# A change to a kernel

A Trainium2 kernel in Tile for eight cores. Each change is traced through the code before it is run; then its result is given, and at the end why.

## The inputs

From the reference program:

~~~python
kernel_name = 'mk_prb_d1_jaxref_r8_add70f'
~~~

The reference program's inputs, by name, type and shape, before any split over the cores:

~~~text
L0_attn_hidden_states: bfloat16 [4, 1024, 128]
L0_attn_W_q: bfloat16 [128, 128]
L0_attn_W_k: bfloat16 [128, 128]
L0_attn_W_v: bfloat16 [128, 128]
L0_attn_W_b: bfloat16 [128, 4]
L0_attn_conv_w_q: bfloat16 [128, 4]
L0_attn_conv_w_k: bfloat16 [128, 4]
L0_attn_conv_w_v: bfloat16 [128, 4]
L0_attn_fir_short_w: bfloat16 [4, 32, 3]
L0_attn_fir_long_w: bfloat16 [4, 32, 31]
L0_attn_W_fuse1: bfloat16 [512, 256]
L0_attn_b_fuse1: bfloat16 [256]
L0_attn_W_fuse2: bfloat16 [256, 16]
L0_attn_b_fuse2: bfloat16 [16]
L0_attn_others_log_tau: bfloat16 [4]
L0_attn_norm_w: bfloat16 [32]
L0_attn_W_o: bfloat16 [128, 128]
L0_ffn_Wgate: bfloat16 [128, 8]
L0_ffn_bgate: bfloat16 [8]
L0_ffn_W1: bfloat16 [8, 128, 256]
L0_ffn_b1: bfloat16 [8, 256]
L0_ffn_W2: bfloat16 [8, 128, 256]
L0_ffn_b2: bfloat16 [8, 256]
L0_ffn_Wg: bfloat16 [8, 256, 256]
L0_ffn_bg: bfloat16 [8, 256]
L0_ffn_Wl: bfloat16 [8, 256, 256]
L0_ffn_bl: bfloat16 [8, 256]
L0_ffn_W3: bfloat16 [8, 256, 128]
L0_ffn_b3: bfloat16 [8, 128]
~~~

## The kernel

This version passes the check below.

~~~python
import numpy as np
import ml_dtypes
import concourse.bass as bass
import concourse.tile as tile
from concourse import mybir
from concourse.libnrt import PhysicalAddress
from concourse.replica_groups import get_dma_mask_from_physical, logical_to_physical_core_id
BF = mybir.dt.bfloat16
F32 = mybir.dt.float32
ALU = mybir.AluOpType
AF = mybir.ActivationFunctionType
AX = mybir.AxisListType
POOL = mybir.EngineType.Pool
X = "L0_attn_hidden_states"
LEVELS = (2, 4, 8, 16, 32, 64)
HALO = 64
N = 512
def input_shard_spec():
    return {X: (("core_a", "core_b"), "hbm", None)}
def _consts():
    i = np.arange(128)
    r, c = i[:, None], i[None, :]
    blocks = {}
    blocks["ident"] = (r == c) * 1.0
    low = (r == c + 1) & (c % 2 == 0)
    blocks["m2l"] = low * 1.0
    blocks["m2u"] = low.T * 1.0
    for b in LEVELS:
        same = (r // (2 * b)) == (c // (2 * b))
        blocks["mu%d" % b] = (same & ((r // b) % 2 == 0) & ((c // b) % 2 == 1)) * 1.0
    blocks["mA"] = (c >= r) * 1.0
    hb = (r // 32) == (c // 32)
    blocks["bo"] = hb * 1.0
    blocks["bo2"] = hb * 2.0
    blocks["bo32"] = hb / 32.0
    blocks["ones"] = np.ones((128, 128))
    blocks["zero"] = np.zeros((128, 128))
    names = list(blocks)
    arr = np.concatenate([blocks[n] for n in names], axis=1).astype(ml_dtypes.bfloat16)
    return names, np.ascontiguousarray(arr)
def _route(arm, rank):
    me = int(arm) % 128
    base = arm.logical - arm.logical % 8
    phys = logical_to_physical_core_id(base + rank, arm.node_id_4)
    pa = PhysicalAddress.from_phys(phys, node_id=arm.node_id_4)
    return dict(pid=pa.pnc, routing_id=pa.rid, dma_engine_mask=get_dma_mask_from_physical(me, phys))
def kernel(tc, ins, outs):
    nc = tc.nc
    V, S, G, PE, SP = nc.vector, nc.scalar, nc.gpsimd, nc.tensor, nc.sync
    I = {k[3:]: v for k, v in ins.items()}
    x = ins[X]
    out = outs[0]
    names, arr = _consts()
    NCONST = arr.shape[1]
    cdram = nc.inline_tensor(arr, name="kconsts")
    from contextlib import ExitStack
    es = ExitStack()
    with es:
        cp = es.enter_context(tc.tile_pool(name="cp", bufs=1))
        wp = es.enter_context(tc.tile_pool(name="wp", bufs=2))
        psA = es.enter_context(tc.tile_pool(name="psA", bufs=4, space=bass.MemoryType.PSUM))
        psF = es.enter_context(tc.tile_pool(name="psF", bufs=3, space=bass.MemoryType.PSUM))
        psO = es.enter_context(tc.tile_pool(name="psO", bufs=1, space=bass.MemoryType.PSUM))
        dp = es.enter_context(tc.tile_pool(name="dp", bufs=1, space=bass.MemoryType.DRAM))
        def ct(name, shape, dt=BF):
            return cp.tile(shape, dt, name=name)
        def pa(dt=F32):
            return psA.tile([128, 512], dt, name="pa", tag="pa")
        def py_():
            return pa()[:, 0:256]
        def pf(dt=F32):
            return psF.tile([128, 512], dt, name="pf", tag="pf")
        x_h = ct("x_h", [HALO, 128])
        x_snd = ct("x_snd", [HALO, 128])
        recvS = ct("recvS", [128, 128])
        recv = ct("recv", [128, 8, 512])
        out_sb = ct("out_sb", [128, 4, 128])
        x_tm = ct("x_tm", [128, 4, 128])
        SP.dma_start(out=x_tm[:], in_=x[0].rearrange("(p t) d -> p t d", t=4))
        S.dma_start(out=x_snd[:], in_=x[0, 512 - HALO:512, :])
        wz = ct("wz", [128, 512])
        V.memset(wz[:].bitcast(F32), 0.0)
        G.memset(x_h[:].bitcast(F32), 0.0)
        G.memset(recvS[:].bitcast(F32), 0.0)
        G.memset(recv[:, 0:3].bitcast(F32), 0.0)
        V.memset(recv[:, 3:8].bitcast(F32), 0.0)
        ccm = es.enter_context(tc.collective(replica_groups=[list(range(8))], shared_outs=[x_h[:], recvS[:], recv[:]], sems=3))
        semH, semS, semO = ccm.sems
        S.preload_act_table_set("natural_log_exp_and_others")
        po = psO.tile([128, 512], F32, name="po", tag="po")
        for i in range(11):
            PE.matmul(po[:], lhsT=wz[:, 0:128], rhs=wz[:], start=True, stop=True)
        epsb = ct("epsb", [128, 4], F32)
        for i, v in enumerate((1e-5, 2e-6, 1e-6, 0.0)):
            V.memset(epsb[:, i:i + 1], v)
        def rsqrt(dst, src, ei, tmp):
            n = src.shape[0]
            S.activation(tmp, src, AF.Ln, bias=epsb[0:n, ei:ei + 1])
            return S.activation(dst, tmp, AF.Exp, scale=-0.5)
        cb = ct("cb", [128, NCONST])
        idt = ct("idt", [128, 128])
        SP.dma_start(out=idt[:], in_=cdram[:, 0:128])
        C = {n: cb[:, i * 128:(i + 1) * 128] for i, n in enumerate(names)}
        ident = idt[:]
        C["ident"] = ident
        wqkv = ct("wqkv", [128, 3, 128])
        cw = ct("cw", [128, 3, 512])
        ld = ((0, "attn_W_q", "attn_conv_w_q"), (1, "attn_W_k", "attn_conv_w_k"), (2, "attn_W_v", "attn_conv_w_v"))
        for i, w, c in (ld[1], ld[0], ld[2]):
            SP.dma_start(out=wqkv[:, i, :], in_=I[w][:, :])
            SP.dma_start(out=cw[:, i, :], in_=I[c][:, :].rearrange("c j -> (c j)").partition_broadcast(128))
            if i == 1:
                SP.dma_start(out=cb[:], in_=cdram[:, :])
        wb = ct("wb", [128, 4])
        SP.dma_start(out=wb[:], in_=I["attn_W_b"][:, :])
        wgate = ct("wgate", [128, 8])
        SP.dma_start(out=wgate[:], in_=I["ffn_Wgate"][:, :])
        bgate = ct("bgate", [128, 8])
        SP.dma_start(out=bgate[:], in_=I["ffn_bgate"][:].partition_broadcast(128))
        fsw = ct("fsw", [128, 3])
        flw = ct("flw", [128, 31])
        SP.dma_start(out=fsw[:], in_=I["attn_fir_short_w"][:, :, :].rearrange("h c j -> (h c) j"))
        SP.dma_start(out=flw[:], in_=I["attn_fir_long_w"][:, :, :].rearrange("h c j -> (h c) j"))
        W1 = ct("W1", [128, 8, 256])
        W2 = ct("W2", [128, 8, 256])
        Wg = ct("Wg", [128, 8, 2, 256])
        Wl = ct("Wl", [128, 8, 2, 256])
        W3 = ct("W3", [128, 8, 2, 128])
        b3 = ct("b3", [8, 128])
        wf1 = ct("wf1", [128, 4, 256])
        wf2 = ct("wf2", [128, 2, 16])
        bf2 = ct("bf2", [128, 16])
        ltau = ct("ltau", [128, 4])
        nw = ct("nw", [128, 1])
        wo = ct("wo", [128, 128])
        brow = ct("brow", [66, 128])
        def load_ffn(lo, hi):
            SP.dma_start(out=W1[:, lo:hi], in_=I["ffn_W1"][lo:hi].rearrange("e h f -> h e f"))
            SP.dma_start(out=W2[:, lo:hi], in_=I["ffn_W2"][lo:hi].rearrange("e h f -> h e f"))
            for Wt, n in ((Wg, "Wg"), (Wl, "Wl"), (W3, "W3")):
                SP.dma_start(out=Wt[:, lo:hi].rearrange("h e k f -> h (e k) f"), in_=I["ffn_" + n][lo:hi].rearrange("e (k h) f -> h (e k) f", h=128))
        for i, n in enumerate(("b1", "b2", "bg", "bl")):
            SP.dma_start(out=brow[16 * i:16 * i + 16, :], in_=I["ffn_" + n][:, :].rearrange("e (k f) -> (e k) f", f=128))
        SP.dma_start(out=brow[64:66, :], in_=I["attn_b_fuse1"][:].rearrange("(k f) -> k f", f=128))
        SP.dma_start(out=ltau[:], in_=I["attn_others_log_tau"][:].partition_broadcast(128))
        load_ffn(0, 2)
        SP.dma_start(out=wf1[:], in_=I["attn_W_fuse1"][:, :].rearrange("(k p) f -> p k f", p=128))
        SP.dma_start(out=wf2[:], in_=I["attn_W_fuse2"][:, :].rearrange("(k p) f -> p k f", p=128))
        SP.dma_start(out=bf2[:], in_=I["attn_b_fuse2"][:].partition_broadcast(128))
        load_ffn(2, 5)
        for h in range(4):
            SP.dma_start(out=nw[32 * h:32 * h + 32, :], in_=I["attn_norm_w"][:].rearrange("(c o) -> c o", o=1))
        SP.dma_start(out=wo[:], in_=I["attn_W_o"][:, :])
        SP.dma_start(out=b3[:], in_=I["ffn_b3"][:, :])
        load_ffn(5, 8)
        for arm in tc.SwitchCoreId([POOL], n=128):
            rank = arm.logical % 8
            if rank % 2 == 0:
                ccm.remote_dma(x_h[:], x_snd[:], remote_sem=semH, **_route(arm, rank + 1))
            else:
                src = logical_to_physical_core_id(arm.logical - 1, arm.node_id_4)
                ne = bin(get_dma_mask_from_physical(src, int(arm) % 128)).count("1")
                ccm.wait_inc(semH, ne, acquire=[x_h[:]])
        hp = tc.high_priority(offset=1000000)
        hp.__enter__()
        st = ct("st", [128, 5, 6], F32)
        mv = ct("mv", [128, 5, 2], F32)
        rstd = ct("rstd", [128, 5], F32)
        for t in range(4):
            V.bn_stats(st[:, t], x_tm[:, t, :])
            V.bn_aggr(mv[:, t], st[:, t])
        lnv = ct("lnv", [128, 5], F32)
        rsqrt(rstd[:, 0:4], mv[:, 0:4, 1], 0, lnv[:, 0:4])
        xn = ct("xn", [128, 5, 128])
        for t in range(4):
            V.tensor_scalar(xn[:, t], x_tm[:, t, :], mv[:, t, 0:1], rstd[:, t:t + 1], ALU.subtract, ALU.mult)
        wf = ct("wf", [128, 3, 4, 128])
        for i in (1, 0, 2):
            G.tensor_mul(wf[:, i], wqkv[:, i, :].unsqueeze(1).to_broadcast([128, 4, 128]),
                         cw[:, i, :].rearrange("p (c j) -> p j c", j=4))
        hst = V.bn_stats(st[0:HALO, 4], x_h[:])
        V.bn_aggr(mv[0:HALO, 4], st[0:HALO, 4])
        hexp = rsqrt(rstd[0:HALO, 4:5], mv[0:HALO, 4:5, 1], 0, lnv[0:HALO, 4:5])
        with tc.issue_after(hexp.ins):
            spre = S.preload_act_table_set("silu_and_others")
        V.tensor_scalar(xn[0:HALO, 4], x_h[:], mv[0:HALO, 4, 0:1], rstd[0:HALO, 4:5], ALU.subtract, ALU.mult)
        xnT = ct("xnT", [128, HALO + N])
        xT = ct("xT", [128, N])
        px = pf(BF)
        for t in range(4):
            PE.transpose(px[:, t * 128:(t + 1) * 128], x_tm[:, t], ident)
        S.copy(xT[:].rearrange("d (p t) -> d t p", t=4), px[:].rearrange("d (t p) -> d t p", t=4))
        pn = pa(BF)
        for t in range(4):
            PE.transpose(pn[:, t * 128:(t + 1) * 128], xn[:, t], ident)
        xd = xnT[:, HALO:].rearrange("d (p t) -> d t p", t=4)
        V.tensor_copy(xd[:, 0:2], pn[:, 0:256].rearrange("d (t p) -> d t p", t=2))
        S.copy(xd[:, 2:4], pn[:, 256:512].rearrange("d (t p) -> d t p", t=2))
        for i in range(5):
            PE.matmul(po[:], lhsT=xn[:, 3], rhs=wz[:], start=True, stop=True)
        ph = pa(BF)
        PE.transpose(ph[:, 0:HALO], xn[0:HALO, 4], ident[0:HALO, 0:HALO])
        V.tensor_copy(xnT[:, 0:HALO], ph[:, 0:HALO])
        xo = xnT[:, HALO:]
        PE.matmul(po[:], lhsT=C["zero"], rhs=xo, start=True, stop=False, skip_group_check=True)
        def tok(ap, t):
            return ap.rearrange("c (p t) -> c t p", t=4)[:, t, :]
        p = pf()
        for t in range(4):
            PE.matmul(p[:, t * 8:(t + 1) * 8], lhsT=tok(xT[:], t), rhs=wgate[:], start=True, stop=True)
        p2 = pf()
        PE.matmul(p2[:, 0:8], lhsT=C["ones"], rhs=wgate[:], start=True, stop=True)
        csg = ct("csg", [128, 8], F32)
        V.tensor_copy(csg[:], p2[:, 0:8])
        bgf = ct("bgf", [128, 8], F32)
        V.tensor_copy(bgf[:], bgate[:])
        gt = ct("gt", [128, 4, 8], F32)
        V.tensor_mul(gt[:], csg[:].unsqueeze(1).to_broadcast([128, 4, 8]), mv[:, 0:4, 0:1].to_broadcast([128, 4, 8]))
        V.tensor_tensor(gt[:], p[:, 0:32].rearrange("p (t e) -> p t e", t=4), gt[:], ALU.subtract)
        V.tensor_mul(gt[:], gt[:], rstd[:, 0:4].unsqueeze(2).to_broadcast([128, 4, 8]))
        V.tensor_add(gt[:], gt[:], bgf[:].unsqueeze(1).to_broadcast([128, 4, 8]))
        m8 = ct("m8", [128, 4, 8], F32)
        for t in range(4):
            V.max(m8[:, t], gt[:, t])
        dd = ct("dd", [128, 4], F32)
        V.tensor_tensor(dd[:], m8[:, :, 0], m8[:, :, 1], ALU.subtract)
        with tc.issue_after(spre.ins):
            S.activation(dd[:], dd[:], AF.Tanh, scale=0.5)
        w2 = ct("w2", [128, 4], F32)
        V.tensor_scalar(w2[:], dd[:], -0.5, 0.5, ALU.mult, ALU.add)
        g1 = ct("g1", [128, 4, 8], F32)
        g2 = ct("g2", [128, 4, 8], F32)
        V.tensor_tensor(g1[:], gt[:], m8[:, :, 0:1].to_broadcast([128, 4, 8]), ALU.is_ge)
        V.tensor_tensor(g2[:], gt[:], m8[:, :, 1:2].to_broadcast([128, 4, 8]), ALU.is_ge)
        V.tensor_mul(g1[:], g1[:], dd[:].unsqueeze(2).to_broadcast([128, 4, 8]))
        V.tensor_mul(g2[:], g2[:], w2[:].unsqueeze(2).to_broadcast([128, 4, 8]))
        comb = ct("comb", [128, 4, 8])
        V.tensor_add(comb[:], g1[:], g2[:])
        bT = ct("bT", [128, 66], F32)
        p = pf(BF)
        PE.transpose(p[:, 0:66], brow[:], ident[0:66, 0:66])
        V.tensor_copy(bT[:], p[:, 0:66])
        Uo = ct("Uo", [128, 6, 4, 4, 128])
        zer = [G.memset(Uo[:, li].bitcast(F32), 0.0) for li in range(6)]
        Yb = ct("Yb", [128, 5, 4, 4, 128])
        zer += [G.memset(Yb[:, li].bitcast(F32), 0.0) for li in range(5)]
        for z in zer:
            tc.add_manual_dep(z.ins, hst.ins.name, mybir.DependencyInfo(mybir.DependencyClass.Sync, mybir.DependencyReason.DATA))
        kT = ct("kT", [128, N])
        qT = ct("qT", [128, N])
        vT = ct("vT", [128, 32 + N])
        def proj(i, dst, mk=pa):
            p = mk()
            for j in (3, 2, 1, 0):
                PE.matmul(p[:, 3 - j:], lhsT=wf[:, i, j], rhs=xnT[:, HALO:HALO - 3 + j + N], start=(j == 3), stop=False, skip_group_check=True)
            for j in (2, 1, 0):
                PE.matmul(p[:, 0:3 - j], lhsT=wf[:, i, j], rhs=xnT[:, HALO - 3 + j:HALO], start=False, stop=(j == 0), skip_group_check=True)
            return S.activation(dst, p[:], AF.Silu)
        sqk = ct("sqk", [128, N])
        sqq = ct("sqq", [128, N])
        kp = ct("kp", [128, N])
        qn = ct("qn", [128, N])
        vp = ct("vp", [128, N])
        rk = ct("rk", [128, N])
        rq = ct("rq", [128, N])
        sb = ct("sb", [128, N])
        thb = ct("thb", [128, N], F32)
        tmp_rk = ct("tmp_rk", [128, N], F32)
        tmp_rq = ct("tmp_rq", [128, N], F32)
        itau = ct("itau", [128, 4], F32)
        wbr = ct("wbr", [128, 4, 32])
        V.tensor_copy(wbr[:], wb[:].unsqueeze(2).to_broadcast([128, 4, 32]))
        proj(1, kT[:])
        V.tensor_mul(sqk[:], kT[:], kT[:])
        qsilu = proj(0, qT[:])
        V.tensor_mul(sqq[:], qT[:], qT[:])
        p = pa()
        PE.matmul(p[:], lhsT=wbr[:].rearrange("p h c -> p (h c)"), rhs=xo, start=True, stop=True)
        with tc.issue_after(qsilu.ins):
            btanh = S.activation(thb[:], p[:], AF.Tanh, scale=0.5)
        with tc.issue_after(btanh.ins):
            pre = S.preload_act_table_set("natural_log_exp_and_others")
        V.tensor_scalar(thb[:], thb[:], 1.0, 1e-18, ALU.add, ALU.max)
        with tc.issue_after(pre.ins):
            p = pa()
            PE.matmul(p[:], lhsT=C["bo2"], rhs=sqk[:], start=True, stop=True)
            rsqrt(rk[:], p[:], 1, tmp_rk[:])
            S.activation(thb[:], thb[:], AF.Ln)
            S.activation(sb[:], thb[:], AF.Exp, scale=0.5)
            p = pa()
            PE.matmul(p[:], lhsT=C["bo"], rhs=sqq[:], start=True, stop=True)
            S.activation(itau[:], ltau[:], AF.Exp, scale=-1.0)
            last_exp = rsqrt(rq[:], p[:], 2, tmp_rq[:])
        V.tensor_mul(rk[:], rk[:], sb[:])
        V.tensor_mul(kp[:], kT[:], rk[:])
        V.tensor_mul(qn[:], qT[:], rq[:])
        TTT = ct("TTT", [128, 4, 1024])
        def Tv(h, w):
            return TTT[:, h, 512 * w:512 * w + 512].rearrange("p (t j) -> p t j", t=4)
        nM = ct("nM", [128, 4, 4, 128])
        AT = ct("AT", [128, 4, 4, 128])
        def bct(ap):
            return ap.unsqueeze(1).to_broadcast([128, 4, ap.shape[-1]])
        def halves(ap, b, which):
            return ap.rearrange("p t (n two b) -> p t n two b", two=2, b=b)[:, :, :, which, :]
        def mask_half(ap, b, which):
            m = ap.rearrange("p (n two b) -> p n two b", two=2, b=b)[:, :, which, :]
            return m.unsqueeze(1).to_broadcast([128, 4, 128 // (2 * b), b])
        i2 = names.index("m2l")
        m2lu = cb[:, i2 * 128:(i2 + 2) * 128]
        for h in range(4):
            hs = slice(32 * h, 32 * h + 32)
            p = pa()
            for t in range(4):
                ts = slice(128 * t, 128 * t + 128)
                PE.matmul(p[:, ts], lhsT=kp[hs, ts], rhs=kp[hs, ts], start=True, stop=True)
            S.activation(nM[:, h].rearrange("p t j -> p (t j)"), p[:], AF.Copy, scale=-1.0)
            V.tensor_mul(TTT[:, h, 0:1024].rearrange("p (w t j) -> p w t j", w=2, t=4),
                         nM[:, h].unsqueeze(1).to_broadcast([128, 2, 4, 128]),
                         m2lu.rearrange("p (w j) -> p w j", w=2).unsqueeze(2).to_broadcast([128, 2, 4, 128]))
            V.tensor_add(TTT[:, h, 0:1024].rearrange("p (n j) -> p n j", n=8), TTT[:, h, 0:1024].rearrange("p (n j) -> p n j", n=8),
                         ident.unsqueeze(1).to_broadcast([128, 8, 128]))
            for li, b in enumerate(LEVELS[:2]):
                V.tensor_mul(halves(Uo[:, li, h], b, 1), halves(nM[:, h], b, 1), mask_half(C["mu%d" % b], b, 1))
        for li, b in enumerate(LEVELS):
            if li >= 2:
                for h in range(4):
                    G.tensor_mul(halves(Uo[:, li, h], b, 1), halves(nM[:, h], b, 1), mask_half(C["mu%d" % b], b, 1))
        with tc.issue_after(last_exp.ins):
            proj(2, vT[:, 32:], pf)
            p = pf()
            for j in range(4):
                PE.matmul(p[:, 0:32], lhsT=wf[:, 2, j], rhs=xnT[:, HALO - 35 + j:HALO - 3 + j], start=(j == 0), stop=(j == 3))
            vsilu = S.activation(vT[:, 0:32], p[:, 0:32], AF.Silu)
        V.tensor_mul(vp[:], vT[:, 32:], sb[:])
        B = ct("B", [128, 4, 4, 64])
        for src, o in ((kp, 32), (vp, 0)):
            p = pf(BF)
            for t in range(4):
                PE.transpose(p[:, t * 128:(t + 1) * 128], src[:, t * 128:(t + 1) * 128], ident)
            S.copy(B[:, :, :, o:o + 32], p[:].rearrange("p (t h d) -> p t h d", t=4, h=4))
        Kt = ct("Kt", [128, 4, 128])
        G.tensor_copy(Kt[:].rearrange("p t (h d) -> p t h d", h=4), B[:, :, :, 32:64])
        hp.__exit__(None, None, None)
        def bias(i, e, f):
            c = 16 * i + 2 * e + f
            return bT[:, c:c + 1]
        zz = {}
        ss = {}
        def pick(late):
            return pa() if late else pf()
        def ffn_x(e, late=False):
            z = wp.tile([128, 2, N], BF, name="z")
            zz[e] = z
            for f in range(2):
                fsl = slice(f * 128, (f + 1) * 128)
                p1 = pick(late)
                PE.matmul(p1[:], lhsT=W1[:, e, fsl], rhs=xo, start=True, stop=True)
                x1 = wp.tile([128, N], BF, name="x1")
                S.activation(x1[:], p1[:], AF.Identity, bias=bias(0, e, f))
                p2 = pick(late)
                PE.matmul(p2[:], lhsT=W2[:, e, fsl], rhs=xo, start=True, stop=True)
                V.scalar_tensor_tensor(z[:, f], p2[:], bias(1, e, f), x1[:], ALU.add, ALU.mult)
        def ffn_g(e, after, late=False):
            z = zz[e]
            for f in range(2):
                fsl = slice(f * 128, (f + 1) * 128)
                p1 = pf()
                for k in range(2):
                    PE.matmul(p1[:], lhsT=Wg[:, e, k, fsl], rhs=z[:, k], start=(k == 0), stop=(k == 1))
                sg = wp.tile([128, N], BF, name="sg")
                with tc.issue_after(after.ins):
                    act = S.activation(sg[:], p1[:], AF.Silu, bias=bias(2, e, f))
                sc = wp.tile([128, N], BF, name="sc", bufs=4)
                (V if e == 7 else G).tensor_mul(sc[:], sg[:], cbc[:, e])
                ss[e, f] = sc
            return act
        def ffn_l(e, late=False):
            z = zz[e]
            oo = wp.tile([128, 2, N], BF, name="oo")
            for f in range(2):
                fsl = slice(f * 128, (f + 1) * 128)
                p2 = pick(late)
                for k in range(2):
                    PE.matmul(p2[:], lhsT=Wl[:, e, k, fsl], rhs=z[:, k], start=(k == 0), stop=(k == 1))
                V.scalar_tensor_tensor(oo[:, f], p2[:], bias(3, e, f), ss[e, f][:], ALU.add, ALU.mult)
            for t in range(4):
                for f in range(2):
                    PE.matmul(po[:, t * 128:(t + 1) * 128], lhsT=tok(oo[:, f], t), rhs=W3[:, e, f], start=False, stop=False, skip_group_check=True)
        EA, EB = 3, 5
        ffn_x(0)
        hp = tc.high_priority(offset=1000000)
        hp.__enter__()
        combT = ct("combT", [8, N])
        p = pf(BF)
        for t in range(4):
            PE.transpose(p[0:8, t * 128:(t + 1) * 128], comb[:, t], ident)
        V.tensor_copy(combT[:].rearrange("e (p t) -> e t p", t=4), p[0:8, :].rearrange("e (t p) -> e t p", t=4))
        cdr = dp.tile([8, N], BF, name="cdr")
        SP.dma_start(out=cdr[:, :], in_=combT[:])
        cbc = ct("cbc", [128, 8, N])
        SP.dma_start(out=cbc[:], in_=cdr[:, :].partition_broadcast(128))
        for t in range(4):
            PE.matmul(po[:, t * 128:(t + 1) * 128], lhsT=tok(combT[:], t), rhs=b3[:], start=False, stop=False, skip_group_check=True)
        hp.__exit__(None, None, None)
        for h in range(4):
            hs = slice(32 * h, 32 * h + 32)
            p = pf()
            for t in range(4):
                ts = slice(128 * t, 128 * t + 128)
                PE.matmul(p[:, ts], lhsT=kp[hs, ts], rhs=qn[hs, ts], start=True, stop=True)
            ATr = wp.tile([128, N], BF, name="ATr", bufs=4)
            S.copy(ATr[:], p[:])
            G.tensor_mul(AT[:, h], ATr[:].rearrange("p (t j) -> p t j", t=4), bct(C["mA"]))
        dg = ct("dg", [128, 34, 128])
        for lo, n, w in [(31, 3, fsw)] + [(j, min(4, 31 - j), flw[:, j:31]) for j in range(0, 31, 4)]:
            V.tensor_mul(dg[:, lo:lo + n], ident.unsqueeze(1).to_broadcast([128, n, 128]),
                         w[:, 0:n].unsqueeze(2).to_broadcast([128, n, 128]))
        fl = ct("fl", [128, N])
        fs = ct("fs", [128, N])
        p = pf()
        for j in range(3):
            PE.matmul(p[:], lhsT=dg[:, 31 + j], rhs=vT[:, 32 - 2 + j:32 - 2 + j + N], start=(j == 0), stop=(j == 2))
        S.copy(fs[:], p[:])
        p = pf()
        for j in range(31):
            PE.matmul(p[:], lhsT=dg[:, j], rhs=vT[:, 2 + j:2 + j + N], start=(j == 0), stop=(j == 30))
        S.copy(fl[:], p[:])
        for e in range(EA):
            last_silu = ffn_g(e, last_exp)
            if e + 1 < EA:
                ffn_x(e + 1)
            ffn_l(e)
        hp = tc.high_priority(offset=1000000)
        hp.__enter__()
        def two(ap, b, which):
            return ap.rearrange("p (n two b) -> p n two b", two=2, b=b)[:, :, which, :]
        def mg_y(li, h):
            b = LEVELS[li]
            py = py_()
            yv = py.rearrange("p (t n b) -> p t n b", t=4, b=b)
            for t in range(4):
                PE.matmul(yv[:, t], lhsT=Uo[:, li, h, t], rhs=two(Tv(h, 0)[:, t], b, 0), start=True, stop=True)
            S.copy(halves(Yb[:, li, h], b, 0), yv)
        def mg_z(li, h):
            b = LEVELS[li]
            last = b == 32
            Y = Yb[:, li, h]
            pz = pa()
            pv = pz[:].rearrange("p (w t n b) -> p w t n b", w=2, t=4, b=b)
            for t in range(4):
                if not last:
                    if h % 2 == 0:
                        PE.matmul(pv[:, 0, t], lhsT=ident, rhs=two(Tv(h, 0)[:, t], b, 0), start=True, stop=False)
                    PE.matmul(pv[:, 0, t], lhsT=Tv(h, 1)[:, t], rhs=two(Y[:, t], b, 0), start=(h % 2 == 1), stop=True)
                PE.matmul(pv[:, 1, t], lhsT=Y[:, t], rhs=two(Tv(h, 1)[:, t], b, 1), start=True, stop=True)
            V.tensor_add(halves(Tv(h, 1), b, 1), halves(Tv(h, 1), b, 1), pv[:, 1])
            if not last:
                if h % 2 == 0:
                    S.copy(halves(Tv(h, 0), b, 0), pv[:, 0])
                else:
                    V.tensor_add(halves(Tv(h, 0), b, 0), halves(Tv(h, 0), b, 0), pv[:, 0])
        units = [(li, h) for li in range(5) for h in range(4)]
        mg_y(*units[0])
        for i in range(len(units)):
            if i + 1 < len(units):
                mg_y(*units[i + 1])
            mg_z(*units[i])
        Ysb = ct("Ysb", [128, 4, 4, 64])
        R = ct("R", [128, 4, 4, 64])
        Ud = ct("Ud", [128, 4, 128])
        Wn = ct("Wn", [128, 4, 128])
        def uw_y(h):
            py = py_()
            pv = py.rearrange("p (t d) -> p t d", t=4)
            for t in range(4):
                PE.matmul(pv[:, t], lhsT=Tv(h, 1)[:, t], rhs=B[:, t, h], start=True, stop=True)
            S.copy(Ysb[:, h], pv)
        def uw_z(h):
            pz = pa()
            zv = pz[:, 0:256].rearrange("p (t d) -> p t d", t=4)
            for t in range(4):
                PE.matmul(zv[:, t], lhsT=Uo[:, 5, h, t], rhs=Ysb[:, h, t], start=True, stop=True)
            V.tensor_add(R[:, h], B[:, :, h], zv)
        def uw_u(h):
            hs = slice(32 * h, 32 * h + 32)
            pu = pa()
            uv = pu[:, 0:256].rearrange("p (t d) -> p t d", t=4)
            for t in range(4):
                PE.matmul(uv[:, t], lhsT=Tv(h, 1)[:, t], rhs=R[:, h, t], start=True, stop=True)
            V.tensor_copy(Ud[:, :, hs], uv[:, :, 0:32])
            S.activation(Wn[:, :, hs], uv[:, :, 32:64], AF.Copy, scale=-1.0)
        uw_y(0)
        for h in range(4):
            if h + 1 < 4:
                uw_y(h + 1)
            uw_z(h)
            if h:
                uw_u(h - 1)
        uw_u(3)
        Gt = ct("Gt", [128, 4, 128])
        Nt = ct("Nt", [128, 4, 128])
        p = pa()
        for t in range(4):
            PE.matmul(p[:, t * 128:(t + 1) * 128], lhsT=Wn[:, t], rhs=Kt[:, t], start=True, stop=False)
            PE.matmul(p[:, t * 128:(t + 1) * 128], lhsT=ident, rhs=ident, start=False, stop=True)
        V.tensor_mul(Gt[:], p[:].rearrange("p (t j) -> p t j", t=4), bct(C["bo"]))
        p = pa()
        for t in range(4):
            PE.matmul(p[:, t * 128:(t + 1) * 128], lhsT=Kt[:, t], rhs=Ud[:, t], start=True, stop=True)
        V.tensor_mul(Nt[:], p[:].rearrange("p (t j) -> p t j", t=4), bct(C["bo"]))
        SPt = [None]
        xs = ct("SP1", [128, 256])
        p = pa()
        PE.matmul(p[:, 0:128], lhsT=Gt[:, 0], rhs=ident, start=True, stop=True)
        S.copy(xs[:, 128:256], p[:, 0:128])
        V.tensor_copy(xs[:, 0:128], Nt[:, 0])
        SPt.append(xs)
        for t in range(1, 4):
            w = 256 if t < 3 else 128
            xs2 = ct("SP%d" % (t + 1), [128, 256])
            p = pa()
            PE.matmul(p[:, 0:w], lhsT=Gt[:, t], rhs=SPt[t][:, 0:w], start=True, stop=True)
            V.tensor_add(xs2[:, 0:128], p[:, 0:128], Nt[:, t])
            if t < 3:
                S.copy(xs2[:, 128:256], p[:, 128:256])
            SPt.append(xs2)
        Send = SPt[4][:, 0:128]
        for arm in tc.SwitchCoreId([POOL], n=128):
            rank = arm.logical % 8
            if rank % 2 == 0:
                r = _route(arm, rank + 1)
                ccm.remote_dma(recvS[:], Send, remote_sem=semS, **r)
            else:
                src = logical_to_physical_core_id(arm.logical - 1, arm.node_id_4)
                ne = bin(get_dma_mask_from_physical(src, int(arm) % 128)).count("1")
                ccm.wait_inc(semS, ne, acquire=[recvS[:]])
        qt = ct("qt", [128, N])
        p = pa()
        for t in range(4):
            for h in range(4):
                PE.matmul(p[32 * h:32 * h + 32, t * 128:(t + 1) * 128], lhsT=Wn[:, t, 32 * h:32 * h + 32], rhs=AT[:, h, t], start=True, stop=True, tile_position=(0, 32 * h))
        V.tensor_add(qt[:], qn[:], p[:])
        qp = ct("qp", [128, N])
        V.tensor_copy(qp[:, 0:128], qt[:, 0:128])
        p = pa()
        for t in range(1, 4):
            PE.matmul(p[:, t * 128:(t + 1) * 128], lhsT=SPt[t][:, 128:256], rhs=qt[:, t * 128:(t + 1) * 128], start=True, stop=True)
        S.copy(qp[:, 128:512], p[:, 128:512])
        pd = pa()
        PE.matmul(pd[:], lhsT=C["zero"], rhs=qn[:], start=True, stop=False, skip_group_check=True)
        for t in range(4):
            ts = slice(128 * t, 128 * t + 128)
            for h in range(4):
                PE.matmul(pd[32 * h:32 * h + 32, ts], lhsT=Ud[:, t, 32 * h:32 * h + 32], rhs=AT[:, h, t], start=False, stop=False, tile_position=(0, 32 * h), skip_group_check=True)
            if t:
                PE.matmul(pd[:, ts], lhsT=SPt[t][:, 0:128], rhs=qt[:, ts], start=False, stop=False, skip_group_check=True)
        PE.matmul(pd[:], lhsT=recvS[:], rhs=qp[:], start=False, stop=True, skip_group_check=True)
        dT = ct("dT", [128, N])
        S.activation(dT[:], pd[:], AF.Copy, scale=float(2.0 ** -0.5))
        hid = ct("hid", [128, 2, N])
        for f in range(2):
            p = pa()
            for k, r in enumerate((xo, fs[:], fl[:], dT[:])):
                PE.matmul(p[:], lhsT=wf1[:, k, f * 128:(f + 1) * 128], rhs=r, start=(k == 0), stop=(k == 3))
            with tc.issue_after(last_silu.ins):
                gel = S.activation(hid[:, f], p[:], AF.Gelu, bias=bT[:, 64 + f:65 + f])
        p = pa()
        for t in range(4):
            for f in range(2):
                PE.matmul(p[:, t * 16:(t + 1) * 16], lhsT=hid[:, f, t * 128:(t + 1) * 128], rhs=wf2[:, f], start=(f == 0), stop=(f == 1))
        lg = ct("lg", [128, 4, 4, 4], F32)
        V.tensor_add(lg[:].rearrange("p t h j -> p t (h j)"), p[:, 0:64].rearrange("p (t c) -> p t c", t=4), bct(bf2[:]))
        zt = ct("zt", [128, 16, 4], F32)
        lgv = lg[:].rearrange("p t h j -> p (t h) j")
        V.tensor_mul(zt[:, :, 0:3].rearrange("p (t h) j -> p t h j", t=4), lg[:, :, :, 0:3],
                     itau[:].unsqueeze(1).unsqueeze(3).to_broadcast([128, 4, 4, 3]))
        mx = ct("mx", [128, 16], F32)
        V.tensor_reduce(mx[:], zt[:, :, 0:3], axis=AX.X, op=ALU.max)
        V.tensor_tensor(zt[:, :, 0:3], zt[:, :, 0:3], mx[:].unsqueeze(2).to_broadcast([128, 16, 3]), ALU.subtract)
        V.tensor_copy(zt[:, :, 3:4], lgv[:, :, 3:4])
        th = ct("th", [128, 16, 4], F32)
        S.activation(th[:], zt[:], AF.Tanh, scale=0.5)
        den = ct("den", [128, 16, 3], F32)
        ex = ct("ex", [128, 16, 3], F32)
        V.tensor_scalar(den[:], th[:, :, 0:3], -1.0, 1.0, ALU.mult, ALU.add)
        V.reciprocal(den[:], den[:])
        V.scalar_tensor_tensor(ex[:], th[:, :, 0:3], 1.0, den[:], ALU.add, ALU.mult)
        sm = ct("sm", [128, 16], F32)
        V.tensor_reduce(sm[:], ex[:], axis=AX.X, op=ALU.add)
        pr = ct("pr", [128, 16], F32)
        V.tensor_scalar(pr[:], th[:, :, 3], 0.5, 0.5, ALU.mult, ALU.add)
        pv_ = ct("pv_", [128, 16], F32)
        V.tensor_scalar(pv_[:], pr[:], 0.09, 0.9, ALU.mult, ALU.add)
        V.tensor_mul(pv_[:], pv_[:], pr[:])
        wgt = ct("wgt", [128, 16], F32)
        V.tensor_scalar(wgt[:], pv_[:], -1.0, 1.0, ALU.mult, ALU.add)
        V.reciprocal(sm[:], sm[:])
        V.tensor_mul(wgt[:], wgt[:], sm[:])
        pp = ct("pp", [128, 16, 4])
        V.tensor_mul(pp[:, :, 0:3], ex[:], wgt[:].unsqueeze(2).to_broadcast([128, 16, 3]))
        V.tensor_copy(pp[:, :, 3], pv_[:])
        ppr = ct("ppr", [128, 4, 4, 4, 32])
        for j in range(4):
            V.tensor_copy(ppr[:, j].rearrange("p t h c -> p (t h) c"), pp[:, :, j].unsqueeze(2).to_broadcast([128, 16, 32]))
        acc = ct("acc", [128, 4, N])
        for j, src in enumerate((fs[:], fl[:], dT[:], vT[:, 32:])):
            p = pa()
            for t in range(4):
                PE.matmul(p[:, t * 128:(t + 1) * 128], lhsT=ppr[:, j, t].rearrange("p h c -> p (h c)"), rhs=ident, start=True, stop=True)
            V.tensor_mul(acc[:, j], src, p[:])
        o = ct("o", [128, N])
        V.tensor_add(acc[:, 0], acc[:, 0], acc[:, 1])
        V.tensor_add(acc[:, 2], acc[:, 2], acc[:, 3])
        V.tensor_add(o[:], acc[:, 0], acc[:, 2])
        osq = ct("osq", [128, N])
        V.tensor_mul(osq[:], o[:], o[:])
        p = pa()
        for t in range(4):
            PE.matmul(p[:, 4 * t:4 * t + 4], lhsT=osq[:, t * 128:(t + 1) * 128], rhs=C["bo32"].rearrange("p (h c) -> p h c", c=32)[:, :, 0], start=True, stop=True)
        ms = ct("ms", [128, 16], F32)
        V.tensor_scalar(ms[:], p[:, 0:16], 1e-5, None, ALU.add)
        I32 = mybir.dt.int32
        ni = ct("ni", [128, 16], I32)
        ny = ct("ny", [128, 16], I32)
        na = ct("na", [128, 16], F32)
        nb = ct("nb", [128, 16], F32)
        V.tensor_single_scalar(ni[:], ms[:].bitcast(I32), 1, ALU.logical_shift_right)
        V.tensor_scalar(ny[:], ni[:], -1.0, 1597463007.0, ALU.mult, ALU.add)
        yc = ny[:].bitcast(F32)
        rms = ct("rms", [128, 16])
        for k in range(3):
            V.tensor_mul(na[:], yc, yc)
            V.scalar_tensor_tensor(nb[:], na[:], -0.5, ms[:], ALU.mult, ALU.mult)
            dst = rms[:] if k == 2 else yc
            V.scalar_tensor_tensor(dst, nb[:], 1.5, yc, ALU.add, ALU.mult)
        rmsr = ct("rmsr", [128, 16, 32])
        V.tensor_copy(rmsr[:], rms[:].unsqueeze(2).to_broadcast([128, 16, 32]))
        orn = pa()
        for t in range(4):
            PE.matmul(orn[:, t * 128:(t + 1) * 128], lhsT=rmsr[:, 4 * t:4 * t + 4].rearrange("p h c -> p (h c)"), rhs=ident, start=True, stop=True)
        on = ct("on", [128, N])
        V.tensor_mul(on[:], o[:], orn[:])
        hp.__exit__(None, None, None)
        nwf = ct("nwf", [128, 1], F32)
        V.tensor_copy(nwf[:], nw[:])
        won = ct("won", [128, 128])
        V.tensor_scalar(won[:], wo[:], nwf[:], None, ALU.mult)
        ffn_x(EA)
        for e in range(EA, 8):
            ffn_g(e, gel)
            if e + 1 < 8:
                ffn_x(e + 1, e >= EB)
            ffn_l(e, e >= EB)
        for t in range(4):
            PE.matmul(po[:, t * 128:(t + 1) * 128], lhsT=tok(on[:], t), rhs=won[:], start=False, stop=(t == 3), skip_group_check=True)
        V.tensor_add(out_sb[:].rearrange("p t d -> p (t d)"), x_tm[:].rearrange("p t d -> p (t d)"), po[:])
        for arm in tc.SwitchCoreId([POOL], n=128):
            rank = arm.logical % 8
            if rank:
                ccm.remote_dma(recv[:, rank, :], out_sb[:].rearrange("p t d -> p (t d)"), remote_sem=semO, **_route(arm, 0))
            else:
                tot = 0
                for r in range(1, 8):
                    src = logical_to_physical_core_id(arm.logical + r, arm.node_id_4)
                    tot += bin(get_dma_mask_from_physical(src, int(arm) % 128)).count("1")
                ccm.wait_inc(semO, tot, acquire=[recv[:]])
        of = out[:, :, :].rearrange("b s d -> (b s) d").rearrange("(r p t) d -> p r (t d)", r=8, t=4)
        SP.dma_start(out=of[:, 0, :], in_=out_sb[:].rearrange("p t d -> p (t d)"))
        SP.dma_start(out=of[:, 1:8, :], in_=recv[:, 1:8, :])
~~~

## The check

Each version is built for the chip and then run in the instruction-level simulator with its race detector on. The run must end, and the outputs must be finite and agree with the reference within bounds. A version can fail by a data race, a semaphore race, a deadlock, NaN or inf, wrong values, a read of memory that it has not written, or a refusal by the build. The simulator fills memory that was never written with NaN and refuses most reads of bytes that still belong to an earlier tile. Tile gives a tile its slot at its first write; tiles of one tag take their slots in the order in which the code first writes them, while other ready work may be reordered; a deadlock over slots is found when the kernel is built.

## Change 1, to the kernel above

~~~diff
--- before.py
+++ after.py
@@ -33,6 +33,7 @@
     blocks["bo"] = hb * 1.0
     blocks["bo2"] = hb * 2.0
     blocks["bo32"] = hb / 32.0
+    blocks["rep"] = (r % 32 == c % 32) * 1.0
     blocks["ones"] = np.ones((128, 128))
     blocks["zero"] = np.zeros((128, 128))
     names = list(blocks)
@@ -248,7 +249,8 @@
             tc.add_manual_dep(z.ins, hst.ins.name, mybir.DependencyInfo(mybir.DependencyClass.Sync, mybir.DependencyReason.DATA))
         kT = ct("kT", [128, N])
         qT = ct("qT", [128, N])
-        vT = ct("vT", [128, 32 + N])
+        VW = 32 + N + 4
+        vT = ct("vT", [128, VW])
         def proj(i, dst, mk=pa):
             p = mk()
             for j in (3, 2, 1, 0):
@@ -274,10 +276,22 @@
         V.tensor_mul(sqk[:], kT[:], kT[:])
         qsilu = proj(0, qT[:])
         V.tensor_mul(sqq[:], qT[:], qT[:])
-        p = pa()
-        PE.matmul(p[:], lhsT=wbr[:].rearrange("p h c -> p (h c)"), rhs=xo, start=True, stop=True)
-        with tc.issue_after(qsilu.ins):
-            btanh = S.activation(thb[:], p[:], AF.Tanh, scale=0.5)
+        pb = pa()
+        PE.matmul(pb[:], lhsT=wbr[:].rearrange("p h c -> p (h c)"), rhs=xo, start=True, stop=True)
+        V.memset(vT[:, 32 + N:], 0.0)
+        vsilu = proj(2, vT[:, 32:32 + N], pf)
+        p = pf()
+        for j in range(4):
+            PE.matmul(p[:, 0:32], lhsT=wf[:, 2, j], rhs=xnT[:, HALO - 35 + j:HALO - 3 + j], start=(j == 0), stop=(j == 3))
+        with tc.issue_after(vsilu.ins):
+            vsilu = S.activation(vT[:, 0:32], p[:, 0:32], AF.Silu)
+        vdr = dp.tile([128, VW], BF, name="vdr")
+        V4 = ct("V4", [128, 4, VW - 4])
+        SP.dma_start(out=vdr[:, :], in_=vT[:])
+        for k in range(4):
+            SP.dma_start(out=V4[32 * k:32 * k + 32], in_=vdr[:, k:k + VW - 4].rearrange("(h c) u -> c h u", h=4))
+        with tc.issue_after(vsilu.ins):
+            btanh = S.activation(thb[:], pb[:], AF.Tanh, scale=0.5)
         with tc.issue_after(btanh.ins):
             pre = S.preload_act_table_set("natural_log_exp_and_others")
         V.tensor_scalar(thb[:], thb[:], 1.0, 1e-18, ALU.add, ALU.max)
@@ -326,13 +340,7 @@
             if li >= 2:
                 for h in range(4):
                     G.tensor_mul(halves(Uo[:, li, h], b, 1), halves(nM[:, h], b, 1), mask_half(C["mu%d" % b], b, 1))
-        with tc.issue_after(last_exp.ins):
-            proj(2, vT[:, 32:], pf)
-            p = pf()
-            for j in range(4):
-                PE.matmul(p[:, 0:32], lhsT=wf[:, 2, j], rhs=xnT[:, HALO - 35 + j:HALO - 3 + j], start=(j == 0), stop=(j == 3))
-            vsilu = S.activation(vT[:, 0:32], p[:, 0:32], AF.Silu)
-        V.tensor_mul(vp[:], vT[:, 32:], sb[:])
+        V.tensor_mul(vp[:], vT[:, 32:32 + N], sb[:])
         B = ct("B", [128, 4, 4, 64])
         for src, o in ((kp, 32), (vp, 0)):
             p = pf(BF)
@@ -350,7 +358,7 @@
         def pick(late):
             return pa() if late else pf()
         def ffn_x(e, late=False):
-            z = wp.tile([128, 2, N], BF, name="z")
+            z = wp.tile([128, 2, N], BF, name="z", bufs=3)
             zz[e] = z
             for f in range(2):
                 fsl = slice(f * 128, (f + 1) * 128)
@@ -412,24 +420,38 @@
             ATr = wp.tile([128, N], BF, name="ATr", bufs=4)
             S.copy(ATr[:], p[:])
             G.tensor_mul(AT[:, h], ATr[:].rearrange("p (t j) -> p t j", t=4), bct(C["mA"]))
-        dg = ct("dg", [128, 34, 128])
-        for lo, n, w in [(31, 3, fsw)] + [(j, min(4, 31 - j), flw[:, j:31]) for j in range(0, 31, 4)]:
-            V.tensor_mul(dg[:, lo:lo + n], ident.unsqueeze(1).to_broadcast([128, n, 128]),
-                         w[:, 0:n].unsqueeze(2).to_broadcast([128, n, 128]))
+        ffn_x(1)
+        ftap = ct("ftap", [128, 34])
+        V.tensor_copy(ftap[:, 0:31], flw[:])
+        V.tensor_copy(ftap[:, 31:34], fsw[:])
+        wcol = ct("wcol", [128, 4, 9])
+        V.memset(wcol[:], 0.0)
+        p = pf()
+        for h in range(4):
+            hs = slice(32 * h, 32 * h + 32)
+            PE.matmul(p[:, 34 * h:34 * h + 34], lhsT=C["rep"][hs, :], rhs=ftap[hs, :], start=True, stop=True, tile_position=(32 * h, 0))
+        pw = p[:, 0:136].rearrange("p (h j) -> p h j", h=4)
+        for k in range(4):
+            ks = slice(32 * k, 32 * k + 32)
+            n = 8 if k < 3 else 7
+            V.tensor_copy(wcol[ks, :, 0:n], pw[ks, :, k:k + 4 * n - 3:4])
+            if k < 3:
+                V.tensor_copy(wcol[ks, :, 8:9], pw[ks, :, 31 + k:32 + k])
+        wfir = ct("wfir", [128, 36, 32])
+        V.tensor_mul(wfir[:], C["rep"][:, 0:32].unsqueeze(1).to_broadcast([128, 36, 32]),
+                     wcol[:].rearrange("p h g -> p (h g)").unsqueeze(2).to_broadcast([128, 36, 32]))
         fl = ct("fl", [128, N])
         fs = ct("fs", [128, N])
-        p = pf()
-        for j in range(3):
-            PE.matmul(p[:], lhsT=dg[:, 31 + j], rhs=vT[:, 32 - 2 + j:32 - 2 + j + N], start=(j == 0), stop=(j == 2))
-        S.copy(fs[:], p[:])
-        p = pf()
-        for j in range(31):
-            PE.matmul(p[:], lhsT=dg[:, j], rhs=vT[:, 2 + j:2 + j + N], start=(j == 0), stop=(j == 30))
-        S.copy(fl[:], p[:])
+        for dst, gs in ((fs, (8,)), (fl, tuple(range(8)))):
+            p = pf()
+            for g in gs:
+                u = 30 if g == 8 else 2 + 4 * g
+                for h in range(4):
+                    PE.matmul(p[32 * h:32 * h + 32, :], lhsT=wfir[:, 9 * h + g], rhs=V4[:, h, u:u + N], start=(g == gs[0]), stop=(g == gs[-1]), tile_position=(0, 32 * h), skip_group_check=True)
+            S.copy(dst[:], p[:])
         for e in range(EA):
             last_silu = ffn_g(e, last_exp)
-            if e + 1 < EA:
-                ffn_x(e + 1)
+            ffn_x(e + 2)
             ffn_l(e)
         hp = tc.high_priority(offset=1000000)
         hp.__enter__()
@@ -604,7 +626,7 @@
         for j in range(4):
             V.tensor_copy(ppr[:, j].rearrange("p t h c -> p (t h) c"), pp[:, :, j].unsqueeze(2).to_broadcast([128, 16, 32]))
         acc = ct("acc", [128, 4, N])
-        for j, src in enumerate((fs[:], fl[:], dT[:], vT[:, 32:])):
+        for j, src in enumerate((fs[:], fl[:], dT[:], vT[:, 32:32 + N])):
             p = pa()
             for t in range(4):
                 PE.matmul(p[:, t * 128:(t + 1) * 128], lhsT=ppr[:, j, t].rearrange("p h c -> p (h c)"), rhs=ident, start=True, stop=True)
@@ -646,11 +668,10 @@
         V.tensor_copy(nwf[:], nw[:])
         won = ct("won", [128, 128])
         V.tensor_scalar(won[:], wo[:], nwf[:], None, ALU.mult)
-        ffn_x(EA)
         for e in range(EA, 8):
             ffn_g(e, gel)
-            if e + 1 < 8:
-                ffn_x(e + 1, e >= EB)
+            if e + 2 < 8:
+                ffn_x(e + 2, e >= EB)
             ffn_l(e, e >= EB)
         for t in range(4):
             PE.matmul(po[:, t * 128:(t + 1) * 128], lhsT=tok(on[:], t), rhs=won[:], start=False, stop=(t == 3), skip_group_check=True)
~~~

### Trace

1. Hunks in order.
   - `_consts`: block `rep` before `ones`; `cb` goes to 16 blocks, 2048 columns.
   - `vT` widens to `VW` = 548 columns.
   - The beta matmul result is renamed `pb` (tag pa). The v projection moves ahead of `btanh`. A memset of `vT[:, 544:548]`, DRAM tile `vdr`, SBUF tile `V4` [128, 4, 544] and five SP DMAs are new.
   - The old v block after `last_exp` goes, and `vp` reads `vT[:, 32:544]`.
   - `z` gets 3 slots.
   - `dg` is replaced by `ftap`, `wcol`, `wfir`, four row-tiled matmuls into one pf tile, and column-tiled FIR matmuls on `V4`. `ffn_x(1)` moves up and `ffn_x(e + 2)` replaces `ffn_x(e + 1)`.
   - `acc` reads `vT[:, 32:544]`.
   - The tail drops `ffn_x(EA)` and uses `e + 2`.

2. Constants. `C` is built by enumerating `names`, so `ones` and `zero` shift together with their columns. `m2l` and `m2u` stay adjacent and in front. `rep` is 1 where r%32 == c%32, exact in bf16. Closed by `C = {n: cb[:, i * 128:(i + 1) * 128] ...}`.

3. Is every byte of `vT` written before `SP.dma_start(out=vdr[:, :], in_=vT[:])`? Columns 544..547 come from the memset, 32..543 from `proj(2, vT[:, 32:32 + N], pf)`, 0..31 from the second Silu. The second Silu reads `xnT[:, 29+j:61+j]`, which for j = 3 ends at 64, inside the halo. All 548 columns have writers under that name.

4. Activation order: the second v Silu follows the first by `tc.issue_after(vsilu.ins)`; `btanh` follows the second, and `pre` follows `btanh`. `spre` has already asked for the silu set. `last_exp` is no longer needed to order the v work. The chain is k/q/v Silu, Tanh, load, Ln/Exp, with no backward edge. `pb` holds one of four pa slots until `btanh`. The v tiles need pf slots, whose earlier users (`px`, the gate tiles, the `bT` transpose) are released by S or V work that waits for nothing in this chain. No cycle.

5. `V4` load. For k the source is `vdr[:, k:k+544]`; k = 3 ends at 547, the last column. The rearranged source is [32, 4, 544], as is `V4[32k:32k+32]`. The SBUF side steps partitions through dim 0 only; the partition regrouping is on the DRAM side. Thus V4[32k+c, h, u] = vT[32h+c, u+k]. The reads of `vdr` follow its write through a tracked DRAM tile, just as for `cdr`. The Trainium skill's "DMA: Bandwidth & Descriptors" demands a completion wait here, and the dependency on the tile supplies it.

6. FIR indexing. Old long term: weight j times vT at 2+j+n. With j = 4g+k and u = 2+4g, the new term reads column 2+4g+k+n, the same. Last trip: g = 7, u = 30, end 542 against 544. Short: g = 8, u = 30, k = 0..2 gives 30+j+n, the same as 32-2+j+n. `wcol` for k = 0 takes 0:29:4, eight entries; k = 2 takes 2..30; k = 3 takes 3:28:4, seven entries. Entries (k=3, g=7) and (k=3, g=8) remain zero from `V.memset(wcol[:], 0.0)`. The data these zeros multiply reaches vT column 544, which is the zeroed pad, so no NaN enters.

7. `wfir[:, 9h+g]` is a [128, 32] stationary operand, diagonal per k block. The output is `p[32h:32h+32]` at `tile_position=(0, 32h)`, which agrees with the start partition. `start` clears only the quadrant written, so four groups in different quadrants of one bank are independent. These are column tiles with all 128 rows, allowed together in one bank.

8. The tap replication is different:
   `PE.matmul(p[:, 34 * h:34 * h + 34], lhsT=C["rep"][hs, :], rhs=ftap[hs, :], start=True, stop=True, tile_position=(32 * h, 0))`.
   Arithmetic first: row m, column 34h+j receives ftap[32h + m%32, j], which is the wanted value, and 4·34 = 136 columns fit the bank. The later `start=True` clears bits, not data, and each group is one matmul, so no sum is lost.

9. Can those four matmuls overlap? h = 0 uses array rows 0..31, h = 1 rows 32..63, h = 2 rows 64..95, h = 3 rows 96..127. All write partitions 0..127, hence all four quadrants, of the same pf bank. Disjoint columns do not separate them: "PSUM — Partial Sum Buffer" in the Trainium skill states that two TensorE writes from different row tiles of one tiling mode into one bank × quadrant collide, with the error at four or more fp32 columns, and here there are 34. Its tensor engine page has different row groups running concurrently, start to start about 4 ns apart. Queue order gives in-order completion but not exclusion. The only dependency between the four is same-engine queue order; no instruction of another engine stands between them by dependence, and no semaphore is taken. Elsewhere in the code, `lhsT=kp[hs, ts]` changes row tile only along with a new `pa()` or `pf()` tile per h, so one bank never sees two row tiles. The suspicion stays open and becomes a finding: a bank conflict.

10. FFN rotation. Before the loop, z0 and z1 exist. e = 0: g(0), x(2), l(0); e = 1: x(3) takes z0's slot after l(0); e = 2: x(4). Tail: e = 3 makes 5, e = 4 makes 6, e = 5 makes 7. At most three `z` are live against 3 slots. `oo`, `sg`, `x1` and `sc` keep their patterns. Every expert 0..7 is made once before `zz[e]` is read. Weights 2..4 come from `load_ffn(2, 5)`.

11. Space per partition, each tile padded to 32 B. Loads through `brow`: 52096. Through `bT`: 59872. `Uo`, `Yb`: 104928. Through `wbr`, with `vT` at 1120: 122720. `V4`: 127072. Through `Kt`: 146528. `combT`, `cbc`: 155744. `ftap` 96, `wcol` 96, `wfir` 2304: 158240. Through `hid`: 175648. Through `won`: 190176. Pool wp: z 6144, x1 2048, sg 2048, sc 4096, oo 4096, ATr 4096, together 22528. Total 212704 against about 212,800, leaving about 100 B. The former total was 212224. It fits on the printed tiles, though barely.

12. New small V operands: the `wfir` multiply has both SBUF inputs starting at partition 0; the `pw[ks]` copies have one PSUM input each, start on quadrant boundaries and write SBUF. Legal.

13. Weighing. Values, indices, slots and ordering across engines close. The open fault is step 9, met on any schedule that issues the four row tiles back to back. The margin of about 100 B ranks second. The forecast is a PSUM bank conflict between the row-tiled replication matmuls, with doubt only over how the simulator treats TensorE against TensorE.

Verdict before the run: it fails with a data race (chance of passing: 40 in 100).

### Result

The version failed with a data race.

~~~text
concourse.bass_interp.WorkerRaceCondition: Worker process crashed during simulation: 1 (exit code 1), 2 (exit code 1), 3 (exit code 1), 4 (exit code 1), 5 (exit code 1), 6 (exit code 1), 7 (exit code 1), 8 (exit code 1)
Worker 1 raised bass_rust.PsumBankConflict: PSUM bank conflict (core 0): PE WRITE(pf_680) and the earlier PE WRITE(pf_680) both use PSUM bank 5, partitions 0-31, and nothing orders them: the earlier instruction is PE instruction #818 and engine PE is only synchronized with PE instructions through #782. PSUM collision: two Tensor Engine matmuls from different row tiles (stationary operands at SBUF partitions 0 and 32, tiling mode 32x128) write the same PSUM bank quadrant (partitions 0-127 and 0-127) without ordering. The PE array runs different row tiles of one tiling mode concurrently; on trn2 [cut]
Prior Instruction I-681 :  PE Matmult wait:S[Activation_88]>=64 out=[dt.float32@pf_680_set:[[512, 128], [1, 34]]] in=[dt.bfloat16@ftap_675_set:[[34, 32], [1, 34]], dt.bfloat16@cb_146_set+1664:[[2048, 32], [1, 128]]] start_tensor_calc=True stop_tensor_calc=True tile_size=(32, 128) tile_position=(0, 0) ldweights=False  layer=timed_kernel
Current Instruction I-682 :  PE Matmult out=[dt.float32@pf_680_set+34:[[512, 128], [1, 34]]] in=[dt.bfloat16@ftap_675_set+1088:[[34, 32], [1, 34]], dt.bfloat16@cb_146_set+67200:[[2048, 32], [1, 128]]] start_tensor_calc=True stop_tensor_calc=True tile_size=(32, 128) tile_position=(32, 0) ldweights=False  layer=timed_kernel
Prior Instruction Traceback:
File "kernel.py", line 432, in kernel
PE.matmul(p[:, 34 * h:34 * h + 34], lhsT=C["rep"][hs, :], rhs=ftap[hs, :], start=True, stop=True, tile_position=(32 * h, 0))
~~~

## Trying a fix

Step 9 found it. I-681 and I-682, from `kernel.py` line 432, write `pf_680`, bank 5, from row tiles at partitions 0 and 32; the message is cut after "on trn2". Each `h` needs its own PSUM tile, which costs no SBUF where step 11 leaves about 100 B.

~~~diff
--- before.py
+++ after.py
@@ -427,15 +427,15 @@
         wcol = ct("wcol", [128, 4, 9])
         V.memset(wcol[:], 0.0)
-        p = pf()
         for h in range(4):
             hs = slice(32 * h, 32 * h + 32)
-            PE.matmul(p[:, 34 * h:34 * h + 34], lhsT=C["rep"][hs, :], rhs=ftap[hs, :], start=True, stop=True, tile_position=(32 * h, 0))
-        pw = p[:, 0:136].rearrange("p (h j) -> p h j", h=4)
-        for k in range(4):
-            ks = slice(32 * k, 32 * k + 32)
-            n = 8 if k < 3 else 7
-            V.tensor_copy(wcol[ks, :, 0:n], pw[ks, :, k:k + 4 * n - 3:4])
-            if k < 3:
-                V.tensor_copy(wcol[ks, :, 8:9], pw[ks, :, 31 + k:32 + k])
+            p = pf()
+            PE.matmul(p[:, 0:34], lhsT=C["rep"][hs, :], rhs=ftap[hs, :], start=True, stop=True, tile_position=(32 * h, 0))
+            pw = p[:, 0:34]
+            for k in range(4):
+                ks = slice(32 * k, 32 * k + 32)
+                n = 8 if k < 3 else 7
+                V.tensor_copy(wcol[ks, h, 0:n], pw[ks, k:k + 4 * n - 3:4])
+                if k < 3:
+                    V.tensor_copy(wcol[ks, h, 8:9], pw[ks, 31 + k:32 + k])
         wfir = ct("wfir", [128, 36, 32])
         V.tensor_mul(wfir[:], C["rep"][:, 0:32].unsqueeze(1).to_broadcast([128, 36, 32]),
~~~

Live tiles of tag pf lie in different banks, and the fourth waits for the copies out of the first, so no bank takes two unordered row tiles. The same `wcol` entries are filled, by 28 copies in place of 7. SBUF is unchanged, and each pf tile is released by V copies that wait for no later tile. The FIR matmuls share one row tile. What remains is a fault in code the first run never reached. Chance of passing: 84 in 100.

The patched version passed the check.

The pass confirms that one `pf` tile per `h` removes the conflict in the simulator; it was not run on a chip. This cures the fault. It gives up the single shared tile: 28 copies replace 7, and the fourth matmul waits for a slot to be released. "Each `h` needs its own PSUM tile" is too strong, since an ordering between the writes would also do. The code shows no second place to mend.

## Why change 1 failed

The rule of step 9 decides, and it is on the Trainium skill's PSUM page: different row tiles of one tiling mode may run together, and must not write one bank quadrant unordered.

Before the change no tap went through a row-tiled matmul: `V.tensor_mul` built `dg`, and the FIR matmuls read all 128 rows.

A chip would be harmed too: the page measures error 1004 at four or more fp32 columns. This kernel on a chip: not run.

The trace in hindsight. The forecast was right, and step 9 decided it: "Queue order gives in-order completion but not exclusion".

Two statements are inexact, and neither touches the fault. Step 5 says that the k = 3 source "ends at 547, the last column": the slice is `vdr[:, 3:547]`, so the last column it reads is 546, and column 547 is never read into `V4`. Step 9 says that elsewhere "one bank never sees two row tiles": the four heads of the `qn` products share three `pf` slots, so a bank does see a second row tile, but only after the `S.copy` of the earlier tile has released the slot, which orders the two. The other numbers agree on a recount: 16 constant blocks, 136 columns, column 544 as the furthest FIR read, and 212704 B against about 212,800 B, which leaves about 100 B.

The result settles two doubts. The checker does test TensorE against TensorE, which step 13 left open, and the failing version fitted in space, since it reached the simulator. The pass of the patched version, which adds no SBUF tile, supports the retained FIR indexing of steps 5 to 7 in the simulator.

To carry over. When small matmuls are split over 32-row groups, check that no two row tiles write the same PSUM bank and quadrant without an ordering between them. Disjoint columns and TensorE queue order do not protect them.
